# A change to a kernel

A Trainium2 kernel in raw Bass. Each change is traced through the code before it is run; then its result is given, and at the end why.

## The inputs

From the reference program:

~~~python
kernel_name = 'mk_decoder_postln_d1_seqx_r8_6ca796'
~~~

The reference program's inputs, by name, type and shape:

~~~text
x: float32 [32, 128, 128]
ctx_1024: float32 [32, 128, 128]
mask_BxS2_bf0: bool [32, 128]
L0_attn_wq: float32 [128, 128]
L0_attn_wk: float32 [128, 128]
L0_attn_wv: float32 [128, 128]
L0_attn_wo: float32 [128, 128]
L0_xattn_Wq: float32 [128, 128]
L0_xattn_bq: float32 [128]
L0_xattn_Wk: float32 [128, 128]
L0_xattn_bk: float32 [128]
L0_xattn_Wv: float32 [128, 128]
L0_xattn_bv: float32 [128]
L0_ffn_Wr: float32 [8, 128]
L0_ffn_br: float32 [8]
L0_ffn_W1: float32 [8, 512, 128]
L0_ffn_b1: float32 [8, 512]
L0_ffn_W2: float32 [8, 128, 512]
L0_ffn_b2: float32 [8, 128]
L0_ffn_gamma: float32 [128]
L0_ffn_beta: float32 [128]
~~~

## The kernel

This version passes the check below. Parts that the changes do not touch are left out, as marked.

~~~python
from contextlib import ExitStack
import concourse.bass as bass
# ... lines 3 to 9 stand in the diff
    E, F = W1.shape[0], W1.shape[1]
    FC = F // P
    TB = 4
    T = B // TB
# ... lines 14 to 23 stand in the diff
            return ctx.enter_context(nc.sbuf_tensor(name, shape, dt))
        counters = []
        def sem(name):
            s = ctx.enter_context(nc.semaphore(name))
            counters.append(s)
            return s
        def after(eng, s, n):
            eng.wait_ge(s, n + CREDIT)
        def after_dma(eng, s, n):
            eng.wait_ge(s, 16 * (n + CREDIT))
        class Chain:
# ... lines 35 to 39 left out
            def settle(self):
                self.eng.wait_ge(self.s, self.n + self.turn)
        X = sb("X", [P, B, D])
# ... lines 43 to 51 left out
        W_T = sb("W_T", [P, 3, D])
        b_qkv = sb("b_qkv", [P, 3, D])
        gam = sb("gam", [P, D])
# ... lines 55 to 63 stand in the diff
        b2_rep = sb("b2_rep", [3 * E, D])
        b2_rest = sb("b2_rest", [3 * E, 2, D])
        b2_parts = sb("b2_parts", [3 * E, 3, D], BF16)
        ident = sb("ident", [P, P])
        ident16 = sb("ident16", [P, P], BF16)
        ones = sb("ones", [P, P])
        sel = sb("sel", [3 * E, E, P], BF16)
        diag = sb("diag", [3 * E, 3, E])
        half = sb("half", [P, B])
        mask8 = sb("mask8", [B, P], U8)
# ... lines 74 to 79 stand in the diff
        w_in = ctx.enter_context(nc.semaphore("w_in"))
        xw_in = ctx.enter_context(nc.semaphore("xw_in"))
        ffn_in = ctx.enter_context(nc.semaphore("ffn_in"))
        out_done = ctx.enter_context(nc.semaphore("out_done"))
        consts = ctx.enter_context(nc.semaphore("consts"))
        prep_pe = ctx.enter_context(nc.semaphore("prep_pe"))
# ... lines 86 to 91 stand in the diff
        pool_chain = ctx.enter_context(nc.semaphore("pool_chain"))
        sq_all = Y
        ssq1 = sb("ssq1", [P, B])
# ... lines 95 to 169 left out
        QT = sb("QT", [P, 2, HG, P])
        KT = sb("KT", [P, 4, HG, P])
        QmT = sb("QmT", [P, 2, HG, P])
        m2 = sb("m2", [P, 4, H])
        PT = W1_raw[:].rearrange("p (a h) q -> p a h q", a=2)
# ... lines 175 to 201 left out
        pv_psum = sem("pv_psum")
        att_ready = sem("att_ready")
        ve2_ready = sem("ve2_ready")
# ... lines 205 to 211 stand in the diff
        topf = sb("topf", [P, TB, 8])
        gap = sb("gap", [P, TB])
        eg = sb("eg", [P, TB])
        eg1 = sb("eg1", [P, TB])
        w_top = sb("w_top", [P, 2, TB])
        oh = sb("oh", [P, 2, TB, E])
# ... lines 218 to 228 stand in the diff
        ve3 = sb("ve3", [P, TB])
        rstd3 = sb("rstd3", [P, TB])
        bn4 = sb("bn4", [P, TB, 6])
        mv4 = sb("mv4", [P, TB, 2])
        ve4 = sb("ve4", [P, TB])
        rstd4 = sb("rstd4", [P, TB])
        xa_ready = sem("xa_ready")
        xaT_psum = sem("xaT_psum")
        xaT_ready = sem("xaT_ready")
        lg_psum = sem("lg_psum")
        gap_ready = sem("gap_ready")
        eg_ready = sem("eg_ready")
        rw_ready = sem("rw_ready")
        rwT_psum = sem("rwT_psum")
# ... lines 243 to 254 stand in the diff
        rstd4_ready = sem("rstd4_ready")
        o4_ready = sem("o4_ready")
        stored = sem("stored")
        def bc(ap, n):
            return ap.unsqueeze(2).broadcast_to((ap.shape[0], ap.shape[1], n))
        def batch(t, i):
            return bass.ds(TB * t + i, 1)
        def tile(t):
            return bass.ds(TB * t, TB)
        def turns(eng, lag, body, chain=None, steps=0):
            for u in range(lag):
                body(u, u % 2, lambda l, u=u: 0 <= u - l < T)
            with eng.Fori(0, (T - lag) // 2) as pair:
                if chain:
                    first = chain.n
                    chain.turn = pair * steps
                for v in range(2):
                    body(2 * pair + (lag + v), (lag + v) % 2, lambda l: True)
            if chain:
                made = chain.n - first
                assert made == steps, f"the loop makes {made} steps"
                chain.turn = 0
# ... lines 277 to 282 stand in the diff
        @block.sync
        def _(sp):
            for s in counters:
                sp.sem_inc(s, 16 * CREDIT if s in (shuffled, y_in, ctx_in, stored) else CREDIT)
            for n, w in enumerate((wq, wk, wv, wo)):
                sp.dma_start(w_raw[:, n, :], w).then_inc(w_in, 16)
            sp.dma_start(mask8[:], mask).then_inc(w_in, 16)
            for c in range(4):
                k = B // 4
                sp.dma_start(X[:, c * k:(c + 1) * k, :],
# ... lines 293 to 297 left out
            sp.dma_start(W1_raw[:], W1.rearrange("e (c p) d -> p (e c) d", p=P)).then_inc(ffn_in, 16)
            sp.dma_start(b1_rows[:], b1.rearrange("e (c p) -> (e c) p", p=P)).then_inc(ffn_in, 16)
            sp.dma_start(W2_raw[:], W2.rearrange("e d f -> d e f")).then_inc(ffn_in, 16)
# ... lines 301 to 328 left out
        def _(pool):
            ch = Chain(pool, pool_chain)
# ... lines 331 to 347 left out
            ch(pool.tensor_tensor(diag[:, 0, :], diag[:, 0, :], diag[:, 1, :], ALU.add))
            ch.settle()
            ch(pool.tensor_tensor(diag[:, 0, :], diag[:, 0, :], diag[:, 2, :], ALU.add))
            ch.settle()
            pool.tensor_tensor(sel[:], bc(diag[:, 0, :], P), sel[:], ALU.mult).then_inc(consts, 1)
            ch(pool.memset(Qa[:], 0.0))
            ch(pool.memset(Ka[:], 0.0))
            ch.settle()
            pool.memset(Qa[:, :, :, HD + 1], 1.0).then_inc(consts, 1)
            pool.memset(Ka[:, :, :, HD], 1.0).then_inc(consts, 1)
            pool.memset(Va[:, :, :, HD], 1.0).then_inc(consts, 1)
# ... lines 359 to 364 stand in the diff
                    if there(0):
                        after(pool, qkv_ready, k + 1)
                        after(pool, s1_ready, k - 1)
                        q = qkv[:, j % 2, 0:D].rearrange("p (h a d) -> p h a d", h=H, a=1)
                        kk = qkv[:, j % 2, D:2 * D].rearrange("p (a t d) -> p a t d", a=1, t=H)
                        pool.tensor_tensor(prod1[:, j % 2, :].rearrange("p (h t d) -> p h t d", h=H, t=H),
                                           q.broadcast_to((P, H, H, HD)), kk.broadcast_to((P, H, H, HD)),
                                           ALU.mult).then_inc(qk_prod, 1)
                    l, i = divmod(j - 1, TB)
                    l = -l
                    if there(l):
# ... lines 376 to 379 left out
                        pool.tensor_tensor(prod2[:, i % 2, :].rearrange("p (h d t) -> p h d t", h=H, d=HD),
                                           a.broadcast_to((P, H, HD, H)), v.broadcast_to((P, H, HD, H)),
                                           ALU.mult).then_inc(av_prod, 1)
                    if j == 3 and there(1):
                        after(pool, ms2_ready, u)
                        pool.tensor_tensor(rms2[:], ms2[:], half[:, 0:TB], ALU.pow).then_inc(rms2_ready, 1)
                    if j == 2 and there(2):
                        after(pool, ve1_ready, u - 1)
                        pool.tensor_tensor(rstd1[:], ve1[:], half[:, 0:TB], ALU.pow).then_inc(rstd1_ready, 1)
            turns(pool, 2, a_turn)
            def b_turn(u, parity, there):
                if there(0):
                    after(pool, x1_ready, u + 1)
                    after(pool, x1T_psum, u)
                    pool.tensor_copy(x1s[:], X[:, tile(u), :]).then_inc(x1s_ready, 1)
                if there(2):
# ... lines 396 to 406 stand in the diff
            pe.wait_ge(prep_dve, 1)
            pe.matmul(PS[:, 0, 0:4], ones[:], w_abs[:], start=True, stop=True).then_inc(prep_pe, 1)
            pe.transpose(PS[:, 1, 0:B], mask_f[:], ident[0:B, 0:B]).then_inc(prep_pe, 1)
            pe.wait_ge(prep_dve, 4)
            for n in range(4):
                last = pe.transpose(PS[:, 2, n * 64:n * 64 + 64].bitcast(BF16), w_int[:, n, :], ident16[:])
            last.then_inc(prep_pe, 1)
            pe.wait_ge(xw_in, 16 * 6)
            for n in range(3):
                last = pe.transpose(PS[:, 3, n * D:(n + 1) * D], W_raw[:, n, :], ident[:])
            last.then_inc(prep_pe, 1)
            pe.wait_ge(ffn_in, 16 * 10)
            pe.transpose(PS[:, 7, 0:E * FC], b1_rows[:], ident[0:E * FC, 0:E * FC]).then_inc(b1_psum, 1)
# ... lines 420 to 432 stand in the diff
                    after(pe, xqT_ready, u)
                    for i in range(TB):
                        last = pe.transpose(PS[:, 0, i * 64:i * 64 + 64].bitcast(BF16), xq[:, i, :], ident16[:])
                    last.then_inc(xqT_psum, 1)
# ... lines 437 to 445 left out
                if there(2):
                    after(pe, yq_ready, u - 1)
                    after(pe, yqT_ready, u - 2)
                    for i in range(TB):
                        last = pe.transpose(PS[:, 3, i * 64:i * 64 + 64].bitcast(BF16), yq[:, i, :], ident16[:])
                    last.then_inc(yqT_psum, 1)
                    after(pe, yqT_ready, u - 1)
                    after(pe, z1_ready, u - 2)
                    for i in range(TB):
                        last = pe.matmul(PS[:, 4, i * D:(i + 1) * D], yqT[:, i, :], w_intT[:, 3, :],
# ... lines 456 to 462 left out
            def b_turn(u, parity, there):
                if there(0):
                    after(pe, x1s_ready, u + 1)
                    after(pe, qmT_ready, TB * u - 3)
                    for i in range(TB):
                        last = pe.transpose(PS[:, 4, i * P:(i + 1) * P], x1s[:, i, :], ident[:])
# ... lines 469 to 471 left out
                    for i in range(TB):
                        last = pe.transpose(PS[:, 5, i * P:(i + 1) * P], cs[:, i, :], ident[:])
                    last.then_inc(cT_psum, 1)
                for j in range(TB):
                    k = TB * u + j
                    l, i = divmod(j - 2, TB)
                    if there(-l):
                        after(pe, qT_ready, k - 1)
                        after(pe, kT_ready, k - 1)
                        for a in range(2):
                            after(pe, p_ready, 2 * (k - 5) + a + 1)
                            after(pe, max_done, 2 * (k - 3) + a + 1)
                            for g in range(HG):
                                for h in (2 * a, 2 * a + 1):
                                    rows = slice(HS * h, HS * h + HS)
                                    last = pe.matmul(PS[:, h, g * P:(g + 1) * P], QT[rows, i % 2, g, :],
# ... lines 488 to 498 left out
                    if there(-l):
# ... lines 500 to 502 left out
                        for g in range(HG):
                            last = pe.transpose(PS[:, 4, g * P:(g + 1) * P],
                                                Qa[:, i, g * HG:(g + 1) * HG, :].rearrange("p h r -> p (h r)"), ident[:])
                        last.then_inc(qT_psum, 1)
                        for g in range(HG):
                            last = pe.transpose(PS[:, 5, g * P:(g + 1) * P],
# ... lines 509 to 511 left out
                    if there(-l):
# ... lines 513 to 515 left out
                        for g in range(HG):
                            last = pe.transpose(PS[:, 4, g * P:(g + 1) * P],
                                                Qa[:, i, g * HG:(g + 1) * HG, :].rearrange("p h r -> p (h r)"), ident[:])
                        last.then_inc(qmT_psum, 1)
                    l, i = divmod(j - 4, TB)
                    if there(-l):
                        after(pe, qmT_ready, k - 3)
                        for a in range(2):
                            after(pe, max_done, 2 * (k - 2) + a + 1 if there(-((j - 2) // TB)) else 2 * B)
                            after(pe, p_ready, 2 * (k - 5) + a + 1)
                            for g in range(HG):
                                for h in (2 * a, 2 * a + 1):
                                    rows = slice(HS * h, HS * h + HS)
                                    last = pe.matmul(PS[:, h, g * P:(g + 1) * P], KT[rows, i, g, :],
                                                     QmT[rows, i % 2, g, :], start=True, stop=True)
                            last.then_inc(scoreT_psum, 1)
                    l, i = divmod(j - 5, TB)
                    if there(-l):
                        after(pe, p_ready, 2 * (k - 4))
                        after(pe, att_ready, k - 5)
                        for h in range(H):
                            last = pe.matmul(PS[:, 7, h * (HD + 1):(h + 1) * (HD + 1)], PT[:, i % 2, h, :],
                                             Va[:, (TB * parity + j - 5) % 8, h, :], start=True, stop=True)
# ... lines 539 to 596 stand in the diff
            act.activation(sq_all[:], X[:], ACT.Square).then_inc(prep_act, 1)
            act.wait_ge(prep_pe, 3)
# ... lines 599 to 608 stand in the diff
            def a_turn(u, parity, there):
                if there(0):
                    after(act, xqT_psum, u + 1)
                    after(act, qkv_psum, TB * u)
                    act.copy(xqT[:].rearrange("p a d -> p (a d)"), PS[:, 0, 0:256].bitcast(BF16)).then_inc(xqT_ready, 1)
                for j in range(TB):
                    if there(0):
# ... lines 616 to 618 left out
                        act.copy(qkv[:, j % 2, :], PS[:, 1 + j % 2, 0:3 * D]).then_inc(qkv_ready, 1)
                    l, i = divmod(j - 1, TB)
                    l = -l
                    if there(l):
# ... lines 623 to 625 left out
                        act.activation(E1[:, i % 2, :], S1d[:, i % 2, :], ACT.Exp,
                                       scale=c_qk[:, batch(u - l, i)]).then_inc(e1_ready, 1)
# ... lines 628 to 636 left out
            def b_turn(u, parity, there):
# ... lines 638 to 643 left out
                for j in range(TB):
                    k = TB * u + j
                    l, i = divmod(j - 1, TB)
                    if there(-l):
                        after(act, qT_psum, k)
                        after(act, score_psum, 2 * (k - 2))
                        act.copy(QT[:, i % 2, :, :].rearrange("p a d -> p (a d)"), PS[:, 4, :]).then_inc(qT_ready, 1)
                        after(act, kT_psum, k)
                        after(act, scoreT_psum, 2 * (k - 4))
                        act.copy(KT[:, i, :, :].rearrange("p a d -> p (a d)"), PS[:, 5, :]).then_inc(kT_ready, 1)
                    l, i = divmod(j - 3, TB)
                    if there(-l):
                        after(act, qmT_psum, k - 2)
                        act.copy(QmT[:, i % 2, :, :].rearrange("p a d -> p (a d)"), PS[:, 4, :]).then_inc(qmT_ready, 1)
                    l, i = divmod(j - 4, TB)
                    if there(-l):
                        after(act, pv_psum, k - 5)
                        for a in range(2):
                            after(act, scoreT_psum, 2 * (k - 4) + a + 1)
                            act.activation(PT[:, i % 2].rearrange("p (g h) q -> p h g q", g=HG)[:, 2 * a:2 * a + 2],
# ... lines 664 to 685 stand in the diff
            step, settle = ch, ch.settle
            def settle_apart():
                settle()
                dve.memset(spare[:], 0.0)
# ... lines 690 to 692 left out
            dve.tensor_reduce(w_abs[:], w_raw[:], AX.X, ALU.add, apply_absolute_value=True).then_inc(prep_dve, 1)
            dve.wait_ge(x_in, 64)
            dve.tensor_reduce(amax1[:], X[:], AX.X, ALU.max, apply_absolute_value=True).then_inc(prep_dve, 1)
            dve.wait_ge(prep_act, 1)
            step(dve.tensor_reduce(ssq1[:], sq_all[:], AX.X, ALU.add))
            settle()
            dve.tensor_scalar(ssq1[:], ssq1[:], 1.0 / D, 1e-6, ALU.mult, ALU.add).then_inc(prep_dve, 1)
# ... lines 700 to 710 left out
            dve.wait_ge(prep_pool, 1)
# ... lines 712 to 719 left out
            dve.tensor_scalar(s1[:], rec1[:], 127.0, None, ALU.mult).then_inc(prep_dve, 1)
            step(dve.tensor_tensor(inv1sq[:], inv1[:], inv1[:], ALU.mult))
            step(dve.tensor_scalar(c_v[:], inv1[:], w_mean[:, 2:3], None, ALU.mult))
            settle()
            dve.tensor_scalar(c_qk[:], inv1sq[:], w_qk[:], HD ** -0.5, ALU.mult, ALU.mult).then_inc(prep_dve, 1)
            dve.wait_ge(ffn_in, 16 * 10)
            step(dve.tensor_tensor(W1_raw[:, :, 0:D - 1], W1_raw[:, :, 0:D - 1],
                                   W1_raw[:, :, D - 1:D].broadcast_to((P, E * FC, D - 1)), ALU.subtract))
            step(dve.tensor_scalar(Wr_raw[:, 0:D - 1], Wr_raw[:, 0:D - 1], Wr_raw[:, D - 1:D], None, ALU.subtract))
            settle()
            step(dve.tensor_copy(Wr_raw[:, D - 1:D], br_col[:]))
# ... lines 731 to 736 stand in the diff
            settle()
            step(dve.tensor_copy(b2_parts[:, 1, :], b2_rest[:, 0, :]))
            settle()
# ... lines 740 to 745 stand in the diff
                    step(dve.bn_stats(bn[:, i, :], z[:, i, :]))
                settle_apart()
                for i in range(TB):
                    step(dve.bn_aggr(mv[:, i, :], bn[:, i, :]))
                settle()
                dve.tensor_scalar(ve[:], mv[:, :, 1], 1e-5, None, ALU.add).then_inc(ready, 1)
            def norm_apply(o, z, mv, rstd):
                for i in range(TB):
                    last = dve.tensor_scalar(o(i), z[:, i, :], mv[:, i, 0:1], rstd[:, i:i + 1], ALU.subtract, ALU.mult)
                    if i < TB - 1:
                        step(last)
                return last
            def a_turn(u, parity, there):
                if there(0):
# ... lines 760 to 764 left out
                    dve.tensor_scalar(xq[:], xq_g[:], ROUND, -ROUND, ALU.add, ALU.add).then_inc(xq_ready, 1)
# ... lines 766 to 831 left out
            def b_turn(u, parity, there):
                for j in range(TB):
# ... lines 834 to 844 left out
                    if there(0):
# ... lines 846 to 853 left out
                        dve.tensor_tensor(Ka[:, j, :, 0:HD], p[:, 1], bb[:, 1], ALU.add).then_inc(qkva_ready, 1)
                    l, i = divmod(j - 6, TB)
                    if there(-l):
# ... lines 857 to 860 left out
                        step(dve.reciprocal(rsum2[:], sum2[:]))
                        settle()
                        dve.tensor_tensor(att2[:, i, :].rearrange("p (h d) -> p h d", h=H), o[:, :, 0:HD],
                                          bc(rsum2[:], HD), ALU.mult).then_inc(att_ready, 1)
                    if j == 1 and there(2):
                        after(dve, att_ready, TB * (u - 1))
                        step(dve.tensor_tensor(z2[:], att2[:], X[:, tile(u - 2), :], ALU.add))
                        settle()
                        norm_stats(z2, bn2, mv2, ve2, ve2_ready)
                    if j == 3 and there(2):
# ... lines 871 to 952 stand in the diff
def kernel(**inputs):
    import numpy as _np
# ... lines 955 to 967 left out
~~~

## The check

Each version is built for the chip and then run in the instruction-level simulator with its race detector on. The run must end, and the outputs must be finite and agree with the reference within bounds. A version can fail by a data race, a semaphore race, a deadlock, NaN or inf, wrong values, a read of memory that it has not written, or a refusal by the build. The simulator fills memory that was never written with NaN and refuses most reads of bytes that still belong to an earlier tile.

## Change 1, to the kernel above

~~~diff
--- before.py
+++ after.py
@@ -3,7 +3,8 @@
 from concourse import mybir
 def decoder_layer(nc, x, ctx_1024, mask, wq, wk, wv, wo, Wq, bq, Wk, bk, Wv, bv,
                   Wr, br, W1, b1, W2, b2, gamma, beta, out):
-    F32, BF16, U8, U32 = mybir.dt.float32, mybir.dt.bfloat16, mybir.dt.uint8, mybir.dt.uint32
+    F32, BF16, F16 = mybir.dt.float32, mybir.dt.bfloat16, mybir.dt.float16
+    U8, U32, I32 = mybir.dt.uint8, mybir.dt.uint32, mybir.dt.int32
     ALU, ACT, AX = mybir.AluOpType, mybir.ActivationFunctionType, mybir.AxisListType
     B, P, D = x.shape
     H, HD = 16, D // 16
@@ -14,10 +15,11 @@
     NT = TB * P
     HS = 32
     HG = D // HS
+    X_SCALE = 8.0
     NEG = -1e30
     ROUND = 1.5 * 2.0 ** 23
-    A_STEPS, B_STEPS, C_STEPS = 86, 64, 49
-    CREDIT = 8
+    A_STEPS, B_STEPS, C_STEPS = 86, 64, 96
+    CREDIT = 16
     ctx = ExitStack()
     with ctx:
         def sb(name, shape, dt=F32):
@@ -55,9 +57,15 @@
         bet = sb("bet", [P, D])
         W1_raw = sb("W1_raw", [P, E * FC, D])
         b1_rows = sb("b1_rows", [E * FC, P])
-        W1_T = sb("W1_T", [P, E * FC, P])
+        W1_hi = sb("W1_hi", [P, E * FC, P], F16)
+        W1_lo = sb("W1_lo", [P, E * FC, P], F16)
         W2_raw = sb("W2_raw", [P, E, F])
-        W2_T = sb("W2_T", [P, E * FC, D])
+        W2_hi = sb("W2_hi", [P, E * FC, D], F16)
+        W2_lo = sb("W2_lo", [P, E * FC, D], F16)
+        w_top_abs = sb("w_top_abs", [P, 2])
+        w_scale = sb("w_scale", [P, 2])
+        b2_scale = sb("b2_scale", [P, 1])
+        o_scale = sb("o_scale", [P, 1])
         Wr_raw = sb("Wr_raw", [E, D])
         br_col = sb("br_col", [E, 1])
         Wr_T = sb("Wr_T", [P, E])
@@ -74,6 +82,7 @@
         mask_f = sb("mask_f", [B, P])
         mask_neg = sb("mask_neg", [P, B])
         spare = sb("spare", [P, 1])
+        spare_pool = sb("spare_pool", [P, 1])
         eiota = sb("eiota", [P, TB, E])
         PS = ctx.enter_context(nc.psum_tensor("PS", [P, 8, 512], F32))
         x_in = ctx.enter_context(nc.semaphore("x_in"))
@@ -86,6 +95,8 @@
         prep_dve = ctx.enter_context(nc.semaphore("prep_dve"))
         prep_act = ctx.enter_context(nc.semaphore("prep_act"))
         prep_pool = ctx.enter_context(nc.semaphore("prep_pool"))
+        w_abs_ready = ctx.enter_context(nc.semaphore("w_abs_ready"))
+        w_split = ctx.enter_context(nc.semaphore("w_split"))
         b1_psum = ctx.enter_context(nc.semaphore("b1_psum"))
         dve_chain = ctx.enter_context(nc.semaphore("dve_chain"))
         act_chain = ctx.enter_context(nc.semaphore("act_chain"))
@@ -205,7 +216,7 @@
         rstd2_ready = sem("rstd2_ready")
         x2_ready = sem("x2_ready")
         xa = sb("xa", [P, TB, D])
-        xaT = sb("xaT", [P, NT])
+        xaT = sb("xaT", [P, 2, NT])
         lg = sb("lg", [P, TB, E])
         top = sb("top", [P, TB, 8])
         topi = sb("topi", [P, TB, 8], U32)
@@ -218,11 +229,12 @@
         rw = sb("rw", [P, TB, E])
         rw_rest = sb("rw_rest", [P, 2, TB, E])
         rw16 = sb("rw16", [P, TB, 3, E], BF16)
-        rwT = sb("rwT", [3 * E, NT], BF16)
+        rwT = sb("rwT", [3 * E, 2, NT], BF16)
         pool2 = W2_raw[:].rearrange("p a b -> p (a b)").rearrange("p (a b) -> p a b", b=NT)
-        hT = pool2[:, 0:4, :]
-        xe = pool2[:, 4:6, :]
-        oT = pool2[:, 6, :]
+        xe = pool2[:, 0:2, :]
+        oT = pool2[:, 2, :]
+        parts = W1_raw[:].rearrange("p a b -> p (a b)").bitcast(F16).rearrange("p (k a b) -> p k a b", k=4, a=4)
+        h_hi, h_lo, x_hi, x_lo = (parts[:, k] for k in range(4))
         z3, n3, g3, z4, o4 = (Y[:, TB * n:TB * (n + 1), :] for n in range(5))
         bn3 = sb("bn3", [P, TB, 6])
         mv3 = sb("mv3", [P, TB, 2])
@@ -243,12 +255,14 @@
         rwT_ready = sem("rwT_ready")
         rwb_psum = sem("rwb_psum")
         xe_ready = sem("xe_ready")
+        xsplit_ready = sem("xsplit_ready")
         h_psum = sem("h_psum")
-        h_act = sem("h_act")
-        h_dve = sem("h_dve")
-        o_chunk = sem("o_chunk")
+        h_hi_ready = sem("h_hi_ready")
+        h_lo_ready = sem("h_lo_ready")
+        down_done = sem("down_done")
         oT_ready = sem("oT_ready")
         y3_psum = sem("y3_psum")
+        z3_ready = sem("z3_ready")
         ve3_ready = sem("ve3_ready")
         rstd3_ready = sem("rstd3_ready")
         ve4_ready = sem("ve4_ready")
@@ -277,6 +291,9 @@
                 chain.n += made * ((T - lag) // 2 - 1)
             for u in range(T, T + lag):
                 body(u, u % 2, lambda l, u=u: 0 <= u - l < T)
+        NC = E * FC
+        def prepared(g):
+            return (1, g + 2) if g + 2 < E else (0, g + 2 - E)
         block = ctx.enter_context(nc.Block())
         def bcast_dma(eng, dst, src, s):
             eng.dma_start(dst, src.rearrange("(a n) -> a n", a=1).broadcast_to((P, src.shape[0]))).then_inc(s, 16)
@@ -359,6 +376,8 @@
             pool.memset(xa[:, :, D - 1], 1.0).then_inc(consts, 1)
             pool.wait_ge(prep_dve, 3)
             pool.tensor_tensor(rms1[:], ssq1[:], half[:], ALU.pow).then_inc(prep_pool, 1)
+            pool.wait_ge(w_abs_ready, 1)
+            pool.partition_all_reduce(w_top_abs[:], w_top_abs[:], P, bass.bass_isa.ReduceOp.max).then_inc(prep_pool, 1)
             def a_turn(u, parity, there):
                 for j in range(TB):
                     k = TB * u + j
@@ -396,11 +415,27 @@
                     after(pool, ve2_ready, u - 1)
                     pool.tensor_tensor(rstd2[:], ve2[:], half[:, 0:TB], ALU.pow).then_inc(rstd2_ready, 1)
             turns(pool, 2, b_turn)
-            with pool.Fori(0, T) as t:
-                after(pool, ve3_ready, t + 1)
-                pool.tensor_tensor(rstd3[:], ve3[:], half[:, 0:TB], ALU.pow).then_inc(rstd3_ready, 1)
-                after(pool, ve4_ready, t + 1)
-                pool.tensor_tensor(rstd4[:], ve4[:], half[:, 0:TB], ALU.pow).then_inc(rstd4_ready, 1)
+            def c_turn(u, parity, there):
+                for n in range(NC):
+                    if n % FC == 2:
+                        split_tile, e = prepared(n // FC)
+                        if there(split_tile):
+                            i = E * (u - split_tile) + e
+                            after(pool, xe_ready, i + 1)
+                            after(pool, h_psum, FC * (i - 3))
+                            pool.tensor_tensor(spare_pool[:], half[:, 0:1], half[:, 0:1], ALU.mult)
+                            pch(pool.tensor_scalar(x_hi[:, e % 4, :], xe[:, e % 2, :], 1.0, None, ALU.mult))
+                            pch.settle()
+                            pool.tensor_tensor(x_lo[:, e % 4, :], xe[:, e % 2, :], x_hi[:, e % 4, :],
+                                               ALU.subtract).then_inc(xsplit_ready, 1)
+                    if n == 7 and there(2):
+                        after(pool, ve3_ready, u - 1)
+                        pool.tensor_tensor(rstd3[:], ve3[:], half[:, 0:TB], ALU.pow).then_inc(rstd3_ready, 1)
+                    if n == 15 and there(2):
+                        after(pool, ve4_ready, u - 1)
+                        pool.tensor_tensor(rstd4[:], ve4[:], half[:, 0:TB], ALU.pow).then_inc(rstd4_ready, 1)
+            pch = ch
+            turns(pool, 2, c_turn, ch, 2 * E)
         @block.tensor
         def _(pe):
             pe.wait_ge(consts, 10)
@@ -420,13 +455,14 @@
             pe.wait_ge(prep_dve, 7)
             for g in range(E * FC // 4):
                 if g >= 1:
-                    pe.wait_ge(prep_act, 3 + g)
+                    pe.wait_ge(w_split, g)
                 for n in range(4):
                     pe.transpose(PS[:, 4, n * P:(n + 1) * P], W1_raw[:, 4 * g + n, :], ident[:])
                     last = pe.transpose(PS[:, 5, n * P:(n + 1) * P], W2_raw[:, g, n * P:(n + 1) * P], ident[:])
                 last.then_inc(prep_pe, 1)
             pe.transpose(PS[:, 6, 0:E], Wr_raw[:], ident[0:E, 0:E]).then_inc(prep_pe, 1)
             pe.wait_ge(prep_act, 12)
+            pe.wait_ge(w_split, E)
             def a_turn(u, parity, there):
                 if there(0):
                     after(pe, xq_ready, u + 1)
@@ -539,58 +575,71 @@
                         last.then_inc(pv_psum, 1)
             turns(pe, 2, b_turn)
             after(pe, att_ready, B)
-            NC = E * FC
-            with pe.Fori(0, T) as t:
-                after(pe, xa_ready, t + 1)
-                for i in range(TB):
-                    last = pe.transpose(PS[:, 6, i * P:(i + 1) * P], xa[:, i, :], ident[:])
-                last.then_inc(xaT_psum, 1)
-                after(pe, xaT_ready, t + 1)
-                for i in range(TB):
-                    last = pe.matmul(PS[:, 6, i * E:(i + 1) * E], xaT[:, i * P:(i + 1) * P], Wr_T[:],
-                                     start=True, stop=True)
-                last.then_inc(lg_psum, 1)
-                after(pe, rw_ready, t + 1)
-                for i in range(TB):
-                    last = pe.transpose(PS[0:3 * E, 6, i * 64:(i + 1) * 64].bitcast(BF16),
-                                        rw16[:, i, :, :].rearrange("p a e -> p (a e)"), ident16[:])
-                last.then_inc(rwT_psum, 1)
-                after(pe, rwT_ready, t + 1)
-                def weights_of(e):
-                    after(pe, xe_ready, E * t + e - 1)
-                    pe.matmul(PS[:, 4 + e % 2, :], sel[:, e, :], rwT[:], start=True, stop=True).then_inc(rwb_psum, 1)
-                def down(n):
-                    after(pe, h_dve if n % 2 else h_act, NC // 2 * t + n // 2 + 1)
-                    pe.matmul(PS[:, 3, :], W2_T[:, n, :], hT[:, n % 4, :], start=False,
-                              stop=(n == NC - 1)).then_inc(o_chunk, 1)
-                weights_of(0)
-                weights_of(1)
-                after(pe, oT_ready, t)
-                for a in range(3):
-                    pe.matmul(PS[:, 3, :], b2_parts[:, a, :], rwT[:], start=(a == 0), stop=False)
+            def c_turn(u, parity, there):
+                def down(n, lag):
+                    i = NC * (u - lag) + n
+                    after(pe, h_lo_ready, i + 1)
+                    o = PS[:, 4 + (parity - lag) % 2, :]
+                    pe.matmul(o, W2_hi[:, n, :], h_hi[:, n % 4, :], start=False, stop=False)
+                    pe.matmul(o, W2_hi[:, n, :], h_lo[:, n % 4, :], start=False, stop=False)
+                    pe.matmul(o, W2_lo[:, n, :], h_hi[:, n % 4, :], start=False,
+                              stop=(n == NC - 1)).then_inc(down_done, 1)
                 for n in range(NC):
-                    e = n // FC
-                    if n % FC == 0:
-                        after(pe, xe_ready, E * t + e + 1)
-                    if n % FC == 1 and 1 <= e < E - 1:
-                        weights_of(e + 1)
-                    if n >= 3:
-                        after(pe, h_dve if (n - 3) % 2 else h_act, NC // 2 * t + (n - 3) // 2 + 1)
-                    else:
-                        m = n - 3 + NC
-                        after(pe, h_dve if m % 2 else h_act, NC // 2 * (t - 1) + m // 2 + 1)
-                    pe.matmul(PS[:, n % 3, :], W1_T[:, n, :], xe[:, e % 2, :], start=True, stop=True).then_inc(h_psum, 1)
-                    if n >= 2:
-                        down(n - 2)
-                down(NC - 2)
-                after(pe, h_dve, NC // 2 * (t + 1))
-                pe.matmul(PS[:, 3, :], W2_T[:, NC - 1, :], hT[:, (NC - 1) % 4, :], start=False,
-                          stop=True).then_inc(o_chunk, 1)
-                after(pe, oT_ready, t + 1)
-                after(pe, ve3_ready, t)
-                for i in range(TB):
-                    last = pe.transpose(PS[:, 7, i * D:(i + 1) * D], oT[:, i * P:(i + 1) * P], ident[:])
-                last.then_inc(y3_psum, 1)
+                    if n == 0 and there(1):
+                        after(pe, oT_ready, u - 2)
+                        for a in range(3):
+                            pe.matmul(PS[:, 4 + (parity - 1) % 2, :], b2_parts[:, a, :], rwT[:, (parity - 1) % 2, :],
+                                      start=(a == 0), stop=False)
+                    if there(1):
+                        i = NC * (u - 1) + n
+                        e = n // FC
+                        if n % FC == 0:
+                            after(pe, xsplit_ready, E * (u - 1) + e + 1)
+                        after(pe, h_lo_ready, i - 3)
+                        pe.matmul(PS[:, n % 4, :], W1_hi[:, n, :], x_hi[:, e % 4, :], start=True, stop=False)
+                        pe.matmul(PS[:, n % 4, :], W1_hi[:, n, :], x_lo[:, e % 4, :], start=False, stop=False)
+                        pe.matmul(PS[:, n % 4, :], W1_lo[:, n, :], x_hi[:, e % 4, :], start=False,
+                                  stop=True).then_inc(h_psum, 1)
+                    if n < 2:
+                        if there(2):
+                            down(NC - 2 + n, 2)
+                    elif there(1):
+                        down(n - 2, 1)
+                    if n % FC == 1:
+                        lag, e = prepared(n // FC)
+                        if there(lag):
+                            i = E * (u - lag) + e
+                            if lag == 0 and e == 0:
+                                after(pe, rwT_ready, u + 1)
+                            after(pe, xe_ready, i)
+                            pe.matmul(PS[:, 6, :], sel[:, e, :], rwT[:, (parity - lag) % 2, :],
+                                      start=True, stop=True).then_inc(rwb_psum, 1)
+                    if n == 4 and there(2):
+                        after(pe, oT_ready, u - 1)
+                        after(pe, rwT_ready, u if there(1) else T)
+                        for i in range(TB):
+                            last = pe.transpose(PS[:, 7, i * D:(i + 1) * D], oT[:, i * P:(i + 1) * P], ident[:])
+                        last.then_inc(y3_psum, 1)
+                    if n == 8 and there(0):
+                        after(pe, xa_ready, u + 1)
+                        after(pe, z3_ready, u - 1)
+                        after(pe, rwT_ready, u)
+                        for i in range(TB):
+                            last = pe.transpose(PS[:, 7, i * P:(i + 1) * P], xa[:, i, :], ident[:])
+                        last.then_inc(xaT_psum, 1)
+                    if n == 11 and there(0):
+                        after(pe, xaT_ready, u + 1)
+                        for i in range(TB):
+                            last = pe.matmul(PS[:, 7, i * E:(i + 1) * E], xaT[:, parity, i * P:(i + 1) * P], Wr_T[:],
+                                             start=True, stop=True)
+                        last.then_inc(lg_psum, 1)
+                    if n == 22 and there(0):
+                        after(pe, rw_ready, u + 1)
+                        for i in range(TB):
+                            last = pe.transpose(PS[0:3 * E, 7, i * 64:(i + 1) * 64].bitcast(BF16),
+                                                rw16[:, i, :, :].rearrange("p a e -> p (a e)"), ident16[:])
+                        last.then_inc(rwT_psum, 1)
+            turns(pe, 2, c_turn)
         @block.scalar
         def _(act):
             act.wait_ge(x_in, 64)
@@ -599,10 +648,12 @@
             act.copy(w_intT[:].rearrange("p a d -> p (a d)"), PS[:, 2, 0:256].bitcast(BF16)).then_inc(prep_act, 1)
             act.wait_ge(prep_pe, 4)
             act.copy(W_T[:].rearrange("p a d -> p (a d)"), PS[:, 3, 0:3 * D]).then_inc(prep_act, 1)
-            for g in range(E * FC // 4):
+            for g in range(E):
                 act.wait_ge(prep_pe, 5 + g)
-                act.copy(W1_T[:, 4 * g:4 * g + 4, :].rearrange("p a d -> p (a d)"), PS[:, 4, :])
-                act.copy(W2_T[:, 4 * g:4 * g + 4, :].rearrange("p a d -> p (a d)"), PS[:, 5, :]).then_inc(prep_act, 1)
+                act.activation(W1_hi[:, FC * g:FC * g + FC, :].rearrange("p a d -> p (a d)"), PS[:, 4, :], ACT.Copy,
+                               scale=w_scale[:, 0:1])
+                act.activation(W2_hi[:, FC * g:FC * g + FC, :].rearrange("p a d -> p (a d)"), PS[:, 5, :], ACT.Copy,
+                               scale=w_scale[:, 1:2]).then_inc(prep_act, 1)
             act.wait_ge(prep_pe, 13)
             act.copy(Wr_T[:], PS[:, 6, 0:E]).then_inc(prep_act, 1)
             act.wait_ge(prep_dve, 6)
@@ -664,22 +715,28 @@
                                            PS[:, 2 * a:2 * a + 2, :].rearrange("p h (g q) -> p h g q", g=HG),
                                            ACT.Exp, scale=HD ** -0.5).then_inc(p_ready, 1)
             turns(act, 2, b_turn)
-            NC = E * FC
-            with act.Fori(0, T) as t:
-                after(act, xaT_psum, t + 1)
-                after(act, h_psum, NC * t)
-                act.copy(xaT[:], PS[:, 6, :]).then_inc(xaT_ready, 1)
-                after(act, gap_ready, t + 1)
-                act.activation(eg[:], gap[:], ACT.Exp).then_inc(eg_ready, 1)
-                after(act, rwT_psum, t + 1)
-                act.copy(rwT[:], PS[0:3 * E, 6, 0:256].bitcast(BF16)).then_inc(rwT_ready, 1)
-                for n in range(0, NC, 2):
-                    after(act, h_psum, NC * t + n + 1)
-                    after(act, o_chunk, NC * t + n - 3)
-                    act.activation(hT[:, n % 4, :], PS[:, n % 3, :], ACT.Relu).then_inc(h_act, 1)
-                after(act, o_chunk, NC * (t + 1))
-                after(act, y3_psum, t)
-                act.copy(oT, PS[:, 3, :]).then_inc(oT_ready, 1)
+            def c_turn(u, parity, there):
+                for n in range(NC):
+                    if there(1):
+                        i = NC * (u - 1) + n
+                        after(act, h_psum, i + 1)
+                        after(act, down_done, i - 3)
+                        act.activation(h_hi[:, n % 4, :], PS[:, n % 4, :], ACT.Relu).then_inc(h_hi_ready, 1)
+                    if n == 2 and there(2):
+                        after(act, down_done, NC * (u - 1))
+                        after(act, y3_psum, u - 2)
+                        act.activation(oT, PS[:, 4 + parity, :], ACT.Copy, scale=o_scale[:]).then_inc(oT_ready, 1)
+                    if n == 9 and there(0):
+                        after(act, xaT_psum, u + 1)
+                        after(act, xe_ready, E * (u - 1))
+                        act.activation(xaT[:, parity, :], PS[:, 7, :], ACT.Copy, scale=X_SCALE).then_inc(xaT_ready, 1)
+                    if n == 17 and there(0):
+                        after(act, gap_ready, u + 1)
+                        act.activation(eg[:], gap[:], ACT.Exp, scale=1 / X_SCALE).then_inc(eg_ready, 1)
+                    if n == 23 and there(0):
+                        after(act, rwT_psum, u + 1)
+                        act.copy(rwT[:, parity, :], PS[0:3 * E, 7, 0:256].bitcast(BF16)).then_inc(rwT_ready, 1)
+            turns(act, 2, c_turn)
         @block.vector
         def _(dve):
             ch = Chain(dve, dve_chain)
@@ -731,6 +788,25 @@
             dve.wait_ge(b1_psum, 1)
             step(dve.tensor_copy(W1_raw[:, :, D - 1], PS[:, 7, 0:E * FC]))
             settle()
+            step(dve.tensor_reduce(w_top_abs[:, 0:1], W1_raw[:].rearrange("p a d -> p (a d)"), AX.X, ALU.max,
+                                   apply_absolute_value=True))
+            step(dve.tensor_reduce(w_top_abs[:, 1:2], W2_raw[:].rearrange("p a d -> p (a d)"), AX.X, ALU.max,
+                                   apply_absolute_value=True))
+            settle()
+            dve.tensor_scalar(w_top_abs[:], w_top_abs[:], 1e-12, None, ALU.max).then_inc(w_abs_ready, 1)
+            dve.wait_ge(prep_pool, 2)
+            scale_bits, top_bits = w_scale[:].bitcast(I32), w_top_abs[:].bitcast(I32)
+            step(dve.tensor_scalar(top_bits, top_bits, 0xFF << 23, None, ALU.bitwise_and))
+            settle()
+            for n, target in enumerate((4, 9)):
+                step(dve.tensor_scalar(scale_bits[:, n:n + 1], top_bits[:, n:n + 1], -1.0,
+                                       float((254 + target) << 23), ALU.mult, ALU.add))
+            settle()
+            step(dve.tensor_scalar(b2_scale[:], w_scale[:, 0:1], w_scale[:, 1:2], X_SCALE, ALU.mult, ALU.mult))
+            settle()
+            step(dve.reciprocal(o_scale[:], b2_scale[:]))
+            step(dve.tensor_scalar(b2_rep[:], b2_rep[:], b2_scale[0:3 * E, :], None, ALU.mult))
+            settle()
             step(dve.tensor_copy(b2_parts[:, 0, :], b2_rep[:]))
             settle()
             step(dve.tensor_tensor(b2_rest[:, 0, :], b2_rep[:], b2_parts[:, 0, :], ALU.subtract))
@@ -740,6 +816,16 @@
             step(dve.tensor_tensor(b2_rest[:, 1, :], b2_rest[:, 0, :], b2_parts[:, 1, :], ALU.subtract))
             settle()
             dve.tensor_copy(b2_parts[:, 2, :], b2_rest[:, 1, :]).then_inc(prep_dve, 1)
+            for g in range(E):
+                dve.wait_ge(prep_act, 4 + g)
+                for n, (hi, lo) in enumerate(((W1_hi, W1_lo), (W2_hi, W2_lo))):
+                    last = dve.scalar_tensor_tensor(lo[:, FC * g:FC * g + FC, :].rearrange("p a d -> p (a d)"),
+                                                    PS[:, 4 + n, :], w_scale[:, n:n + 1],
+                                                    hi[:, FC * g:FC * g + FC, :].rearrange("p a d -> p (a d)"),
+                                                    ALU.mult, ALU.subtract)
+                    if n == 0:
+                        step(last)
+                last.then_inc(w_split, 1)
             dve.wait_ge(prep_dve, 7)
             def norm_stats(z, bn, mv, ve, ready):
                 for i in range(TB):
@@ -871,82 +957,91 @@
                         after(dve, rstd2_ready, u - 1)
                         norm_apply(lambda i: X[:, batch(u - 2, i), :], z2, mv2, rstd2).then_inc(x2_ready, 1)
             turns(dve, 2, b_turn, ch, B_STEPS)
-            NC = E * FC
-            start = ch.n
-            with dve.Fori(0, T) as t:
-                ch.turn = C_STEPS * t
-                after(dve, xaT_psum, t)
-                after(dve, x2_ready, T)
-                dve.tensor_copy(xa[:, :, 0:D - 1], X[:, tile(t), 0:D - 1]).then_inc(xa_ready, 1)
-                after(dve, lg_psum, t + 1)
-                step(dve.tensor_copy(lg[:].rearrange("p a e -> p (a e)"), PS[:, 6, 0:TB * E]))
-                settle_apart()
-                for i in range(TB):
-                    step(dve.max(top[:, i, :], lg[:, i, :]))
-                settle_apart()
-                for i in range(TB):
-                    step(dve.max_index(topi[:, i, :], top[:, i, :], lg[:, i, :]))
-                dve.tensor_tensor(gap[:], top[:, :, 1], top[:, :, 0], ALU.subtract).then_inc(gap_ready, 1)
-                settle()
-                step(dve.tensor_copy(topf[:], topi[:]))
-                after(dve, eg_ready, t + 1)
-                step(dve.tensor_scalar(eg1[:], eg[:], 1.0, None, ALU.add))
-                settle()
-                step(dve.reciprocal(w_top[:, 0, :], eg1[:]))
-                for n in range(2):
-                    step(dve.tensor_tensor(oh[:, n], eiota[:], topf[:, :, n:n + 1].broadcast_to((P, TB, E)), ALU.is_equal))
-                settle()
-                step(dve.tensor_tensor(w_top[:, 1, :], eg[:], w_top[:, 0, :], ALU.mult))
-                step(dve.tensor_tensor(oh[:, 0], oh[:, 0], bc(w_top[:, 0, :], E), ALU.mult))
-                settle()
-                step(dve.tensor_tensor(oh[:, 1], oh[:, 1], bc(w_top[:, 1, :], E), ALU.mult))
-                settle()
-                step(dve.tensor_tensor(rw[:], oh[:, 0], oh[:, 1], ALU.add))
-                settle()
-                after(dve, rwT_psum, t)
-                step(dve.tensor_copy(rw16[:, :, 0, :], rw[:]))
-                settle()
-                step(dve.tensor_tensor(rw_rest[:, 0], rw[:], rw16[:, :, 0, :], ALU.subtract))
-                settle()
-                step(dve.tensor_copy(rw16[:, :, 1, :], rw_rest[:, 0]))
-                settle()
-                step(dve.tensor_tensor(rw_rest[:, 1], rw_rest[:, 0], rw16[:, :, 1, :], ALU.subtract))
-                settle()
-                dve.tensor_copy(rw16[:, :, 2, :], rw_rest[:, 1]).then_inc(rw_ready, 1)
-                after(dve, xaT_ready, t + 1)
-                def scale_x(e):
-                    after(dve, rwb_psum, E * t + e + 1)
-                    dve.tensor_tensor(xe[:, e % 2, :], xaT[:], PS[:, 4 + e % 2, :], ALU.mult).then_inc(xe_ready, 1)
-                scale_x(0)
-                scale_x(1)
-                for n in range(1, NC, 2):
-                    after(dve, h_psum, NC * t + n + 1)
-                    after(dve, o_chunk, NC * t + n - 3)
-                    dve.tensor_scalar(hT[:, n % 4, :], PS[:, n % 3, :], 0.0, None, ALU.max).then_inc(h_dve, 1)
-                    e = n // FC + 1
-                    if n % FC == 1 and 2 <= e < E:
-                        after(dve, h_psum, NC * t + FC * (e - 1))
-                        scale_x(e)
-                after(dve, y3_psum, t + 1)
-                step(dve.tensor_tensor(z3[:], PS[:, 7, :].rearrange("p (a d) -> p a d", a=TB), X[:, tile(t), :], ALU.add))
-                settle()
-                norm_stats(z3, bn3, mv3, ve3, ve3_ready)
-                after(dve, rstd3_ready, t + 1)
-                step(norm_apply(lambda i: n3[:, i, :], z3, mv3, rstd3))
-                settle()
-                gb = gam[:].unsqueeze(1).broadcast_to((P, TB, D))
-                be = bet[:].unsqueeze(1).broadcast_to((P, TB, D))
-                step(dve.tensor_tensor(g3[:], n3[:], gb, ALU.mult))
-                settle()
-                step(dve.tensor_tensor(n3[:], g3[:], be, ALU.add))
-                settle()
-                step(dve.tensor_tensor(z4[:], n3[:], X[:, tile(t), :], ALU.add))
-                settle()
-                norm_stats(z4, bn4, mv4, ve4, ve4_ready)
-                after(dve, rstd4_ready, t + 1)
-                after_dma(dve, stored, t)
-                norm_apply(lambda i: o4[:, i, :], z4, mv4, rstd4).then_inc(o4_ready, 1)
-            assert ch.n - start == C_STEPS, f"the loop makes {ch.n - start} steps"
+            after(dve, x2_ready, T)
+            gb = gam[:].unsqueeze(1).broadcast_to((P, TB, D))
+            be = bet[:].unsqueeze(1).broadcast_to((P, TB, D))
+            def c_turn(u, parity, there):
+                for n in range(NC):
+                    if there(1):
+                        after(dve, h_hi_ready, NC * (u - 1) + n + 1)
+                        dve.scalar_tensor_tensor(h_lo[:, n % 4, :], PS[:, n % 4, :], 0.0, h_hi[:, n % 4, :],
+                                                 ALU.max, ALU.subtract).then_inc(h_lo_ready, 1)
+                    if n % FC == 1:
+                        lag, e = prepared(n // FC)
+                        if there(lag):
+                            i = E * (u - lag) + e
+                            after(dve, rwb_psum, i + 1)
+                            after(dve, xsplit_ready, i - 1)
+                            dve.tensor_tensor(xe[:, e % 2, :], xaT[:, (parity - lag) % 2, :], PS[:, 6, :],
+                                              ALU.mult).then_inc(xe_ready, 1)
+                    if n == 0 and there(0):
+                        after(dve, xaT_psum, u)
+                        dve.tensor_copy(xa[:, :, 0:D - 1], X[:, tile(u), 0:D - 1]).then_inc(xa_ready, 1)
+                    if n == 14 and there(0):
+                        after(dve, lg_psum, u + 1)
+                        step(dve.tensor_copy(lg[:].rearrange("p a e -> p (a e)"), PS[:, 7, 0:TB * E]))
+                        settle_apart()
+                        for i in range(TB):
+                            step(dve.max(top[:, i, :], lg[:, i, :]))
+                        settle()
+                        dve.tensor_tensor(gap[:], top[:, :, 1], top[:, :, 0], ALU.subtract).then_inc(gap_ready, 1)
+                    if n == 15 and there(0):
+                        for i in range(TB):
+                            step(dve.max_index(topi[:, i, :], top[:, i, :], lg[:, i, :]))
+                        settle()
+                        step(dve.tensor_copy(topf[:], topi[:]))
+                        settle()
+                        for a in range(2):
+                            step(dve.tensor_tensor(oh[:, a], eiota[:], topf[:, :, a:a + 1].broadcast_to((P, TB, E)),
+                                                   ALU.is_equal))
+                    if n == 18 and there(0):
+                        after(dve, eg_ready, u + 1)
+                        step(dve.tensor_scalar(eg1[:], eg[:], 1.0, None, ALU.add))
+                        settle()
+                        step(dve.reciprocal(w_top[:, 0, :], eg1[:]))
+                        settle()
+                        step(dve.tensor_tensor(w_top[:, 1, :], eg[:], w_top[:, 0, :], ALU.mult))
+                        step(dve.tensor_tensor(oh[:, 0], oh[:, 0], bc(w_top[:, 0, :], E), ALU.mult))
+                        settle()
+                        step(dve.tensor_tensor(oh[:, 1], oh[:, 1], bc(w_top[:, 1, :], E), ALU.mult))
+                        settle()
+                        step(dve.tensor_tensor(rw[:], oh[:, 0], oh[:, 1], ALU.add))
+                        settle()
+                    if n == 19 and there(0):
+                        step(dve.tensor_copy(rw16[:, :, 0, :], rw[:]))
+                        settle()
+                        step(dve.tensor_tensor(rw_rest[:, 0], rw[:], rw16[:, :, 0, :], ALU.subtract))
+                        settle()
+                        step(dve.tensor_copy(rw16[:, :, 1, :], rw_rest[:, 0]))
+                        settle()
+                        step(dve.tensor_tensor(rw_rest[:, 1], rw_rest[:, 0], rw16[:, :, 1, :], ALU.subtract))
+                        settle()
+                        dve.tensor_copy(rw16[:, :, 2, :], rw_rest[:, 1]).then_inc(rw_ready, 1)
+                    if n == 5 and there(2):
+                        after(dve, y3_psum, u - 1)
+                        dve.tensor_tensor(z3[:], PS[:, 7, :].rearrange("p (a d) -> p a d", a=TB), X[:, tile(u - 2), :],
+                                          ALU.add).then_inc(z3_ready, 1)
+                        after(dve, z3_ready, u - 1)
+                        norm_stats(z3, bn3, mv3, ve3, ve3_ready)
+                    if n == 9 and there(2):
+                        after(dve, rstd3_ready, u - 1)
+                        step(norm_apply(lambda i: n3[:, i, :], z3, mv3, rstd3))
+                        settle()
+                    if n == 10 and there(2):
+                        step(dve.tensor_tensor(g3[:], n3[:], gb, ALU.mult))
+                        settle()
+                    if n == 11 and there(2):
+                        step(dve.tensor_tensor(n3[:], g3[:], be, ALU.add))
+                        settle()
+                    if n == 12 and there(2):
+                        step(dve.tensor_tensor(z4[:], n3[:], X[:, tile(u - 2), :], ALU.add))
+                        settle()
+                        norm_stats(z4, bn4, mv4, ve4, ve4_ready)
+                    if n == 16 and there(2):
+                        after(dve, rstd4_ready, u - 1)
+                        after_dma(dve, stored, u - 2)
+                        norm_apply(lambda i: o4[:, i, :], z4, mv4, rstd4).then_inc(o4_ready, 1)
+            turns(dve, 2, c_turn, ch, C_STEPS)
 _INS = ["x", "ctx_1024", "mask_BxS2_bf0", "L0_attn_wq", "L0_attn_wk", "L0_attn_wv", "L0_attn_wo",
         "L0_xattn_Wq", "L0_xattn_bq", "L0_xattn_Wk", "L0_xattn_bk", "L0_xattn_Wv", "L0_xattn_bv",
         "L0_ffn_Wr", "L0_ffn_br", "L0_ffn_W1", "L0_ffn_b1", "L0_ffn_W2", "L0_ffn_b2", "L0_ffn_gamma", "L0_ffn_beta"]
~~~

### Trace

1. Hunks in order.
- Dtypes F16 and I32, `X_SCALE`, `C_STEPS = 96`, `CREDIT = 16`.
- `W1_T`/`W2_T` become fp16 hi/lo pairs. Scale tiles, `spare_pool`, `w_abs_ready` and `w_split` are added.
- `xaT` and `rwT` get two slots. `hT` goes, `xe`/`oT` move in `W2_raw`, and `parts` overlays `W1_raw`.
- New semaphores are `xsplit_ready`, `h_hi_ready`, `h_lo_ready`, `down_done` and `z3_ready`. `prepared` is added.
- Pool gains an all-reduce and a pipelined `c_turn`. PE, ACT and DVE get `c_turn` too, with banks 0-3 for h, 4-5 for out, 6 for rwb and 7 for the rest.
- DVE prep computes scales and low parts.

2. Shapes. HG = 4 gives D = 128. `pool2` with NT = 512 and the 32 transposes give E = 8, FC = 4, NC = 32. `parts`: 32*128 fp32 is 8192 fp16, which equals 4*4*512. `xe` takes 0:2 and `oT` takes 2 of eight 512-wide rows. Two fp16 halves take the bytes of one fp32 weight tile, so growth is about 3 KiB (`xaT` 2 KiB, `rwT` 1 KiB). The total cannot be formed from the print.

3. Does DVE make 96 steps? At n=14: 1+4. At n=15: 4+1+2. At n=18: 6. At n=19: 4. At n=5: 8. At n=9: 4. At n=10 and 11: 2. At n=12: 1+8. At n=16: 3. The sum is 48, twice 48 is 96. Pool makes 8 per body, and 2*E = 16. Both asserts hold.

4. Prep waits. `prep_act` is 1, 2, 3 before the weight loop, so g=0 gives 4, matching `dve.wait_ge(prep_act, 4 + g)`, and Wr gives 12. `prep_pe` is 4 before, 5..12 in the loop, 13 for Wr. PE overwrites banks 4 and 5 only after `w_split, g`, which follows both DVE reads. Is `w_scale` written before ACT reads it? PE starts at `prep_dve, 7`, the increment on `b2_parts[:, 2]`, after settled scale writes, and ACT waits for PE. Closed.

5. Cycle through Pool? Pool waits `w_abs_ready` after giving `prep_pool` 1. DVE needs that 1, b1 from PE and DMAs, then waits for 2, given by the all-reduce. Nothing before it needs Pool's a phase.

6. Scale bits. `0xFF << 23` isolates exponent e. Then (258 - e) << 23 for W1 and (263 - e) << 23 for W2. The Vector engine's arithmetic is fp32, exact only below 2^24 for general integers, as the Trainium skill's VectorE page says. These are multiples of 2^23 with small factors, so they are exact. The constant exceeds int32, but it is a float immediate and the result fits. The scaled W1 maximum is in [16, 32), W2 in [512, 1024).

7. Does fp16 overflow in `h_hi`? A LayerNorm row has norm about 11.3, times 8 is about 90. A W1 row has norm at most 32*11.3 = 362. The product is about 32.7k, below 65504, apart from the bias column's small contribution. The logits carry 8, undone by `scale=1 / X_SCALE`. The output carries 8*s1*s2, b2 is multiplied by the same, and `o_scale` is its reciprocal. Dropping lo*lo costs about 2^-22.

8. Ring of h, item i = 32(u-1)+n. PE writes bank n%4 after `h_lo_ready, i - 3`, so item i-4 has been read by DVE, which itself followed ACT. ACT writes `h_hi` after `down_done, i - 3`. DVE's `h_lo` follows `h_hi_ready`, hence the same release. `down` waits `h_lo_ready, i + 1`. For i=0 the waits are 13 with credit 16. No two engines share a bank unordered here.

9. x ring. u=0 prepares e=0 and 1 at g=6 and 7. PE at n=25 waits `rwT_ready, 1`. DVE makes xe 0, then Pool at n=26 waits h_psum of -12+16 = 4. Slot e%4 is freed by FC*(i-3), the end of item i-4. Slot e%2 is freed by `xsplit_ready, i - 1`. Bank 6 is rewritten after `xe_ready, i`. A smaller credit of 8 would have made this wait negative; 16 covers it. `x_hi` is settled before `x_lo` increments, which the GPSIMD page asks only for cross-core reads anyway.

10. DVE no longer waits `xaT_ready`. PE waited it at n=11 and the rwb matmul comes later on PE, so `rwb_psum` carries it. The removed `rwT_psum` wait before `rw16`: DVE at n=14 waits `lg_psum, u + 1`, and that matmul is later on PE than the former rw16 transposes. The TensorE page states that matmuls complete in program order. Closed.

11. Bank 7 over a middle turn: y3 (n=4, after `rwT_ready, u`), DVE read with z3 (n=5), xa (n=8, after `z3_ready, u - 1`), ACT read (9), lg (11), DVE read (14), rw (22, after `rw_ready`), ACT read (23). Each hand-over has a wait. At u=T+1 the count for n=4 becomes T, the final value.

12. Out banks. Tile u-1 starts at n=0 in 4+(parity-1)%2 after `oT_ready, u - 2`, the reader of tile u-3. Tile u-2 ends with lag 2 at n=0 and 1. ACT reads 4+parity at n=2 after `down_done, NC * (u - 1)`. Only one `start=True` group lives in each bank, so its clear harms no other.

13. Deadlock with real order. ACT 17 needs gap from DVE 14. DVE 14 needs lg from PE 11, which needs ACT 9, which needs PE 8, which needs DVE 5 and PE 4, which needs ACT 2. PE 17 needs h_lo of item 13, ahead of DVE's block. Pool 7 gives rstd3 for DVE 9, with Pool 6 needing xe from DVE 5, placed before the norm. Pool 15 gives rstd4 for DVE 16. PE 22 needs DVE 19, then ACT 23. All arrows point backwards in n. At u=T+1 only lag-2 parts remain.

14. DVE hazards. `max` is settled before gap and max_index, topi before topf, oh by the settle in n=18. `z3_ready, u - 1` covers the z3 read. The xaT slot is reused after `xe_ready, E * (u - 1)`. `parts` overlays `PT`; PE's `att_ready, B` and DVE's `x2_ready, T` precede any write. Other overlays of `W2_raw` in left-out lines cannot be checked.

15. Legality. Each new `scalar_tensor_tensor` has one PSUM input and one SBUF input, with fp16 output to SBUF. Pool touches SBUF only. Matmul pairs are fp16 with fp16 or bf16 with bf16. The integer immediate and `partition_all_reduce` depend on the builder; the Trainium skill does not say how it takes them.

16. Weighing: no fault followed to an end. The riskiest new access is the overwrite of `h_hi` and `x_hi` slots while matmuls read them, closed by `after(act, down_done, i - 3)` and `after(pool, h_psum, FC * (i - 3))`. Leftover risk lies in builder rules for the new operations and unseen overlays. The forecast is a pass.

Verdict before the run: it passes the check (chance of passing: 80 in 100).

### Result

The version passed the check.

## Why change 1 passed

A near version was refused by the build:

~~~text
AssertionError: ran out of SBUF while allocating tensor h_hi (dt.float16[128, 4, 512]); need 4096B, have 2784B (base=226560, top=229344)
  line 1060, in kernel: decoder_layer(nc, *args)
  line 235, in decoder_layer: h_hi = sb("h_hi", [P, 4, NT], F16)
  line 26, in sb: return ctx.enter_context(nc.sbuf_tensor(name, shape, dt))
~~~

From that version to this one:

~~~diff
--- before.py
+++ after.py
@@ -19,6 +19,6 @@
     NEG = -1e30
     ROUND = 1.5 * 2.0 ** 23
-    A_STEPS, B_STEPS, C_STEPS = 86, 64, 100
-    CREDIT = 8
+    A_STEPS, B_STEPS, C_STEPS = 86, 64, 96
+    CREDIT = 16
     ctx = ExitStack()
     with ctx:
@@ -83,4 +83,5 @@
         mask_neg = sb("mask_neg", [P, B])
         spare = sb("spare", [P, 1])
+        spare_pool = sb("spare_pool", [P, 1])
         eiota = sb("eiota", [P, TB, E])
         PS = ctx.enter_context(nc.psum_tensor("PS", [P, 8, 512], F32))
@@ -233,8 +234,6 @@
         xe = pool2[:, 0:2, :]
         oT = pool2[:, 2, :]
-        h_hi = sb("h_hi", [P, 4, NT], F16)
-        h_lo = sb("h_lo", [P, 4, NT], F16)
-        x_hi = sb("x_hi", [P, 4, NT], F16)
-        x_lo = sb("x_lo", [P, 4, NT], F16)
+        parts = W1_raw[:].rearrange("p a b -> p (a b)").bitcast(F16).rearrange("p (k a b) -> p k a b", k=4, a=4)
+        h_hi, h_lo, x_hi, x_lo = (parts[:, k] for k in range(4))
         z3, n3, g3, z4, o4 = (Y[:, TB * n:TB * (n + 1), :] for n in range(5))
         bn3 = sb("bn3", [P, TB, 6])
@@ -425,4 +424,5 @@
                             after(pool, xe_ready, i + 1)
                             after(pool, h_psum, FC * (i - 3))
+                            pool.tensor_tensor(spare_pool[:], half[:, 0:1], half[:, 0:1], ALU.mult)
                             pch(pool.tensor_scalar(x_hi[:, e % 4, :], xe[:, e % 2, :], 1.0, None, ALU.mult))
                             pch.settle()
@@ -617,5 +617,5 @@
                     if n == 4 and there(2):
                         after(pe, oT_ready, u - 1)
-                        after(pe, rwT_ready, u)
+                        after(pe, rwT_ready, u if there(1) else T)
                         for i in range(TB):
                             last = pe.transpose(PS[:, 7, i * D:(i + 1) * D], oT[:, i * P:(i + 1) * P], ident[:])
~~~

The risk is space, then reuse of bytes. The near version gave `h_hi`, `h_lo`, `x_hi` and `x_lo` tiles of their own: four of 4*512*2 = 4096 B per partition, 16384 B in all. The message shows 2784 B left when the first was asked for. This version takes them as `parts` of `W1_raw`, which holds 32*128*4 = 16384 B, exactly the four. The refusal thus sits in the lines that differ. The rule comes from the message: a tensor must fit below `top`.

The reuse is sound because earlier readers are done. PE's transposes of `W1_raw` precede `prep_pe` 12, and the splits finish before `pe.wait_ge(w_split, E)`. `PT` also lies in `W1_raw`; its last reads end before `after(pe, att_ready, B)`. DVE passes `after(dve, x2_ready, T)` before it makes any `xe`, and that needs all of `att_ready`. Pool's `x_hi` waits for `xe_ready`, and ACT's `h_hi` waits for `h_psum`, so no new write can come before those gates.

Within the rings, `after(act, down_done, i - 3)` and `after(pool, h_psum, FC * (i - 3))` free the slots. The simulator pass settles nothing about the chip; there it is not run.

The trace in hindsight. The forecast was right. Steps 8, 9 and 14 decided it: ring waits and the `PT` overlay. Step 13 is false in part: "PE 17 needs h_lo of item 13, ahead of DVE's block". The first matmul there waits for item 13, but `down(15, 1)` in the same trip waits for item 15, which DVE writes after its n=14 block. It still closes, as that block needs only PE 11. Step 2 left the space total open; the result settles it, as the near refusal left 2784 B. Step 15 left the integer immediate and `partition_all_reduce` to the builder; the build took both. Step 15 is also false where it says that matmul pairs are fp16 with fp16 or bf16 with bf16: the router matmul at n=11 pairs fp32 `xaT` with fp32 `Wr_T`, which is a matched pair as before the change, so the forecast stands. Step 14's unseen `W2_raw` overlays rested on left-out lines; no fault showed. The step counts 48, 96 and 16 recount correctly.

To carry over. When new tiles are laid over an older buffer to save SBUF, check that their bytes fit in it and list every earlier reader and writer of those bytes, aliases such as `PT` included, then find the wait that places each before the first new write.
